# A change to a kernel

A Trainium2 kernel in raw Bass. Each change is traced through the code before it is run; then its result is given, and at the end why.

## The inputs

From the reference program:

~~~python
kernel_name = 'mk_adj_preln_d1_adj_r2_0ad647'
_drawn_inputs = setup_inputs
def setup_inputs(seed: int=0):
    np.random.seed(seed)
    _w = jnp.asarray
    def _rec_inputs():
        import jax
        import jax.numpy as jnp
        _gk = jax.random.key(seed)
        x = 7.22e-05 + 1 * jax.random.normal(jax.random.fold_in(_gk, 1), (64, 128, 1024), jnp.float32)
        _a = jax.random.bernoulli(jax.random.fold_in(_gk, 2), 0.0625, (128, 128))
        _a = jnp.logical_or(_a, jnp.swapaxes(_a, -1, -2))
        _a = jnp.logical_or(_a, jnp.eye(128, dtype=bool))
        _af = _a.astype(jnp.float32)
        _af = _af * jax.random.uniform(jax.random.fold_in(_gk, 3), (128, 128), jnp.float32, 0.05, 0.27663)
        adj = _af
        return (x, adj)
    x, adj = _rec_inputs()
    def _L0_gnn_setup():
        import jax, jax.numpy as jnp
        import numpy as np
        N, B, T = (1024, 16, 128)
        key = jax.random.key(seed)
        k1, k2, k3, k4 = jax.random.split(key, 4)
        x = jax.random.normal(k1, (B, T, N), dtype=jnp.float32)
        weight = jax.random.normal(k2, (T, T), dtype=jnp.float32) * (1.0 / np.sqrt(T))
        bias = jax.random.normal(k3, (T,), dtype=jnp.float32) * 0.01
        u = jax.random.uniform(k4, (N * N, 2), dtype=jnp.float32, minval=1e-06, maxval=1.0 - 1e-06)
        gumbel = -jnp.log(-jnp.log(u))
        return {'x': x, 'weight': weight, 'bias': bias, 'gumbel': gumbel}
    _L0_gnn_all = _L0_gnn_setup()
    _L0_gnn_in = {k: v for k, v in _L0_gnn_all.items() if k in ('bias', 'gumbel')}
    del _L0_gnn_all
    return {'x': x, 'adj': adj, 'L0_gnn_bias': _L0_gnn_in['bias'], 'L0_gnn_gumbel': _L0_gnn_in['gumbel']}
def setup_inputs(seed=0):
    import zlib
    import numpy as np
    out = dict(_drawn_inputs(seed))
    spreads = {}
    factors = {'L0_gnn_bias': 8.0, 'L0_gnn_gumbel': 12.466}
    for name, (base, spread) in spreads.items():
        noise = np.random.default_rng([zlib.crc32(name.encode()), seed]).standard_normal(out[name].shape)
        drawn = base * np.exp(spread * noise) if base else spread * noise
        out[name] = jnp.asarray(drawn.astype(out[name].dtype))
    for name, factor in factors.items():
        out[name] = (out[name] * factor).astype(out[name].dtype)
    return out
~~~

## The kernel

This version passes the check below. Parts that the changes do not touch are left out, as marked.

~~~python
from contextlib import ExitStack
import concourse.bass as bass
from concourse import mybir
FP32 = mybir.dt.float32
BF16 = mybir.dt.bfloat16
ALU = mybir.AluOpType
ACT = mybir.ActivationFunctionType
AX_X = mybir.AxisListType.X
RMAX = bass.bass_isa.ReduceOp.max
def gnn_kernel(nc, x, weight, bias, gumbel, out):
    B, T, N = x.shape
    C = N // 128
    HALF = 512
    PAIRS = B // 2
    EPS = 1e-5
    GROUP = 4
    ROUNDS = PAIRS // GROUP
    KEPT = 2 * ROUNDS
    XPAIRS = 8
    PROD = 7
    FOLD = 6
    gum = gumbel.rearrange("(c p d) k -> c p (d k)", c=C, p=128)
    bias_col = bias.rearrange("(p a) -> p a", a=1)
    ctx = ExitStack()
    with ctx:
        def sb(name, shape, dt=FP32):
            return ctx.enter_context(nc.sbuf_tensor(name, shape, dt))
        def sem(name):
            return ctx.enter_context(nc.semaphore(name))
        ident = sb("ident", [128, 128])
        identb = sb("identb", [128, 128], BF16)
        ones = sb("ones", [128, 128])
        w_sb = sb("w_sb", [128, T])
        bias_sb = sb("bias_sb", [128, 1])
        eps_sb = sb("eps_sb", [128, 1])
# ... lines 36 to 43 stand in the diff
        wide = sb("wide", [128, N])
        kept = sb("kept", [128, KEPT, N])
        region1 = sb("region1", [128, XPAIRS * 2 * N])
        xin = region1[:, :].rearrange("p (s b n) -> p s b n", s=XPAIRS, b=2)
        sim = region1[:, 0:4 * N].rearrange("p (s n) -> p s n", s=4)
        dis = region1[:, 4 * N:8 * N].rearrange("p (s n) -> p s n", s=4)
        graph = region1[:, 0:C * N].rearrange("p (c n) -> p c n", c=C)
        squares = region1[:, C * N:(C + 2) * N].rearrange("p (s n) -> p s n", s=2)
        masks = region1[:, (C + 2) * N:(C + 3) * N].bitcast(BF16).rearrange("p (s n) -> p s n", s=2)
        KC = C // 2
        b11, b21 = graph[:, 0:KC, 0:HALF], graph[:, KC:C, 0:HALF]
        b12, b22 = graph[:, 0:KC, HALF:N], graph[:, KC:C, HALF:N]
        t1 = b12
        t2, t3, t4 = (region1[:, C * N + f * KC * HALF:C * N + (f + 1) * KC * HALF].rearrange("p (c n) -> p c n", c=KC)
                      for f in range(3))
        region2 = sb("region2", [128, 16 * N])
        h1 = region2[:, 0:4 * N].rearrange("p (s n) -> p s n", s=4)
        adj = region2[:, 8 * N:12 * N].bitcast(BF16).rearrange("p (c n) -> p c n", c=C)
        nmask = region2[:, 12 * N:16 * N].bitcast(BF16).rearrange("p (c n) -> p c n", c=C)
        gin = [region2[:, f * N:(f + 2) * N].rearrange("p (n k) -> p n k", k=2) for f in (4, 6, 12, 14, 0, 2)]
        GSLOTS = len(gin)
        x2 = region2[:, 0:4 * N].rearrange("p (s b n) -> p s b n", s=2, b=2)
        h2 = region2[:, 4 * N:6 * N].rearrange("p (b n) -> p b n", b=2)
        xw = region2[:, 6 * N:10 * N].rearrange("p (s b c o) -> p s b c o", s=2, b=2, c=C)
# ... lines 68 to 73 stand in the diff
        s_const = sem("s_const")
        s_in = sem("s_in")
        s_x = [sem(f"s_x{k}") for k in range(XPAIRS)]
# ... lines 77 to 83 stand in the diff
        s_odd = sem("s_odd")
        s_hw = sem("s_hw")
        s_kept = sem("s_kept")
        s_dve = sem("s_dve")
        s_sum = sem("s_sum")
        s_sq = sem("s_sq")
        s_col = sem("s_col")
        s_guard = sem("s_guard")
        s_root = sem("s_root")
        s_diag = sem("s_diag")
        s_rep = sem("s_rep")
        s_unit = sem("s_unit")
        s_g = [sem(f"s_g{k}") for k in range(GSLOTS)]
        s_dot = sem("s_dot")
        s_sim = sem("s_sim")
        s_dis = sem("s_dis")
        s_score0 = sem("s_score0")
        s_score1 = sem("s_score1")
        s_adj = sem("s_adj")
        s_tr = sem("s_tr")
        s_sym = sem("s_sym")
        s_nm = sem("s_nm")
        s_cnt = sem("s_cnt")
        s_pmax = sem("s_pmax")
        s_gmax = sem("s_gmax")
        s_com = sem("s_com")
        s_csq = sem("s_csq")
# ... lines 111 to 118 stand in the diff
        s_xw = sem("s_xw")
        s_comb = sem("s_comb")
        s_prod = sem("s_prod")
        s_p1 = sem("s_p1")
        s_fold = sem("s_fold")
        s_y = sem("s_y")
        s_st = [sem(f"s_st{k}") for k in range(2)]
        block = ctx.enter_context(nc.Block())
        def wait(eng, s, value):
            if not isinstance(value, int) or value > 0:
                eng.wait_ge(s, value)
        def rounds_to_last(eng, count, body):
            body(0)
            with eng.Fori(1, count - 1) as r:
                body(r)
            body(count - 1)
        def rounds(eng, count, body):
            body(0)
            with eng.Fori(1, count) as r:
                body(r)
        def blk(j):
            return slice(128 * j, 128 * j + 128)
        def half(j):
            return slice(HALF * j, HALF * j + HALF)
        PSUM3 = (0, 2, 6)
        @block.sync
        def _(sp):
            sp.dma_start(w_sb[:, :], weight).then_inc(s_in, 16)
            sp.dma_start(bias_sb[:, :], bias_col).then_inc(s_in, 16)
            def load_pairs(r):
                for k in range(XPAIRS):
                    wait(sp, s_h, (r - 1) * (2 * XPAIRS) + 2 * k + 2)
                    sp.dma_start(xin[:, k, :, :],
                                 x[bass.ds(r * (2 * XPAIRS) + 2 * k, 2), :, :].rearrange("b t n -> t b n")
                                 ).then_inc(s_x[k], 16)
            rounds(sp, PAIRS // XPAIRS, load_pairs)
            for i in range(C):
                if 4 <= i < GSLOTS:
                    sp.wait_ge(s_even, PAIRS)
                    sp.wait_ge(s_odd, PAIRS)
# ... lines 159 to 162 left out
            def load_pair(k, pair):
                sp.dma_start(x2[:, k % 2, :, :], x[bass.ds(pair * 2, 2), :, :].rearrange("b t n -> t b n")
                             ).then_inc(s_x2[k % 2], 16)
            load_pair(0, 0)
            load_pair(1, 1)
            def stores(q):
                for k in range(GROUP):
                    pair = q * GROUP + k
                    for b in (1, 0):
                        sp.wait_ge(s_fold, pair * FOLD + (FOLD - b))
                        sp.dma_start(out[bass.ds(pair * 2 + b, 1), :, :].rearrange("a t n -> t (a n)"),
                                     x2[:, k % 2, b, :]).then_inc(s_st[k % 2], 16)
                    if not (isinstance(q, int) and q == ROUNDS - 1 and k >= GROUP - 2):
                        sp.wait_ge(s_st[k % 2], q * (GROUP * 16) + (k // 2 + 1) * 32)
                        load_pair(k, pair + 2)
            rounds_to_last(sp, ROUNDS, stores)
            for slot in range(2):
                sp.wait_ge(s_st[slot], 16 * PAIRS)
        @block.gpsimd
        def _(pool):
            pool.memset(ones[:, :], 1.0).then_inc(s_const, 1)
            pool.memset(eps_sb[:, :], EPS).then_inc(s_const, 1)
            pool.memset(hsum[:, :], 0.0).then_inc(s_const, 1)
            pool.wait_ge(s_const, 3)
            pool.affine_select(out=ident[:, :], in_=ones[:, :], compare_op=ALU.is_equal, fill=0.0, base=0,
                               pattern=[[-1, 128]], channel_multiplier=1).then_inc(s_const, 1)
            pool.wait_ge(s_const, 4)
            pool.tensor_copy(identb[:, :], ident[:, :]).then_inc(s_const, 1)
            def add_even(r):
                for k in range(XPAIRS):
                    pair = r * XPAIRS + k
                    pool.wait_ge(s_h, pair * 2 + 1)
                    wait(pool, s_even, pair)
                    pool.tensor_tensor(hsum[:, :], hsum[:, :], h1[:, 2 * (k % 2), :], ALU.add).then_inc(s_even, 1)
            rounds(pool, PAIRS // XPAIRS, add_even)
            for i in range(C):
                pool.wait_ge(s_dis, i + 1)
                pool.wait_ge(s_g[i % GSLOTS], 16 * (i // GSLOTS + 1))
                pool.tensor_tensor(dis[:, i % 4, :], dis[:, i % 4, :], gin[i % GSLOTS][:, :, 1], ALU.add
# ... lines 202 to 213 stand in the diff
                    pool.wait_ge(s_x2[slot], q * (GROUP * 8) + (k // 2 + 1) * 16)
                    for b, f, step, u in ((0, 1, 1, fold[:, 1, :]), (1, 0, 1, fold[:, 1, :]), (1, 1, 2, fold3)):
                        pool.wait_ge(s_fold, pair * FOLD + step)
                        pool.tensor_tensor(x2[:, slot, b, half(f)], x2[:, slot, b, half(f)], u, ALU.add
                                           ).then_inc(s_y, 1)
            rounds(pool, ROUNDS, add_x)
        @block.scalar
        def _(act):
# ... lines 222 to 228 stand in the diff
                wait(act, s_even, pair - 1)
                wait(act, s_odd, pair - 1)
                for b in range(2):
                    n = pair * 2 + b
                    act.activation(h1[:, 2 * (k % 2) + b, :], xin[:, k % XPAIRS, b, :], ACT.Relu,
                                   bias=shift[:, bass.ds(n, 1)], scale=rstd[:, bass.ds(n, 1)]).then_inc(s_h, 1)
            def first(r):
# ... lines 236 to 250 stand in the diff
            act.wait_ge(s_guard, 1)
            act.activation(node[:, 1, :], node[:, 0, :], ACT.Sqrt).then_inc(s_root, 1)
            for i in range(C):
                act.wait_ge(s_dot, i + 1)
                if i >= 4:
                    act.wait_ge(s_adj, i - 3)
                act.activation(sim[:, i % 4, :], bank(PSUM3[i % 3], 2), ACT.Copy, scale=0.5, bias=0.5
                               ).then_inc(s_sim, 1)
                act.wait_ge(s_sim, i + 1)
                act.activation(dis[:, i % 4, :], sim[:, i % 4, :], ACT.Copy, scale=-1.0, bias=1.0).then_inc(s_dis, 1)
            for i in range(C):
                act.wait_ge(s_nm, i + 1)
                if i >= 2:
# ... lines 264 to 275 stand in the diff
                    if k == 0:
                        act.activation(to.rearrange("p (a n) -> p a n", a=1), kept[:, bass.ds(q * 2 + b, 1), :],
                                       ACT.Copy).then_inc(s_xw, 1)
                    else:
                        act.wait_ge(s_hw2, q * (2 * GROUP - 2) + 2 * k + b - 1)
                        act.activation(to, bank(4 + 2 * b, 2), ACT.Copy).then_inc(s_xw, 1)
            act.wait_ge(s_adj, C)
# ... lines 283 to 302 stand in the diff
                        take(0, q + 1)
            rounds_to_last(act, ROUNDS, second)
        @block.vector
# ... lines 306 to 353 stand in the diff
                ins.then_inc(s_dve, 1)
                dve.wait_ge(s_dve, chain[0])
            def inverse_root(n, scale):
                dve.wait_ge(s_root, n)
                step(dve.reciprocal(node[:, 2, :], node[:, 1, :]))
                step(dve.tensor_tensor(node[:, 3, :], node[:, 2, :], node[:, 2, :], ALU.mult))
                step(dve.tensor_tensor(node[:, 4, :], node[:, 3, :], node[:, 0, :], ALU.mult))
                step(dve.tensor_scalar(node[:, 3, :], node[:, 4, :], -0.5, 1.5, ALU.mult, ALU.add))
                step(dve.scalar_tensor_tensor(out=node[:, 5, :], in0=node[:, 3, :], scalar=scale, in1=node[:, 2, :],
# ... lines 363 to 370 stand in the diff
            dve.wait_ge(s_col, 1)
# ... lines 372 to 379 stand in the diff
                dve.tensor_tensor(sim[:, i % 4, :], sim[:, i % 4, :], gin[i % GSLOTS][:, :, 0], ALU.add
                                  ).then_inc(s_score0, 1)
            score0(0)
            for i in range(C):
                if i + 1 < C:
                    score0(i + 1)
                dve.wait_ge(s_score0, i + 1)
                dve.wait_ge(s_score1, i + 1)
                dve.tensor_tensor(adj[:, i, :], sim[:, i % 4, :], dis[:, i % 4, :], ALU.is_gt).then_inc(s_adj, 1)
            for i in range(C):
                dve.wait_ge(s_tr, i + 1)
                dve.tensor_tensor(nmask[:, i, :], ps[:, 4 + i % 2, :].bitcast(BF16), adj[:, i, :], ALU.max
                                  ).then_inc(s_sym, 1)
                dve.wait_ge(s_sym, i + 1)
# ... lines 394 to 437 stand in the diff
                s1, s2, s3, s4 = (sums[:, k % 2, c, :, :] for c in range(4))
                dve.wait_ge(s_xw, pair * 2 + 2)
                dve.tensor_tensor(s1, a21, a22, ALU.add).then_inc(s_comb, 1)
                dve.tensor_tensor(s3, a11, a21, ALU.subtract).then_inc(s_comb, 1)
                dve.wait_ge(s_comb, pair * 4 + 1)
# ... lines 443 to 458 stand in the diff
                    def result(b, f, product, bank_):
                        dve.wait_ge(s_prod, pair * PROD + product)
                        dve.tensor_tensor(x2[:, slot, b, half(f)], bank_, x2[:, slot, b, half(f)], ALU.add
                                          ).then_inc(s_fold, 1)
                    dve.wait_ge(s_y, pair * 3 + 3)
                    result(1, 1, 4, bank_d)
                    dve.wait_ge(s_prod, pair * PROD + 5)
                    dve.scalar_tensor_tensor(out=x2[:, slot, 0, half(0)], in0=bank_a, scalar=bias_sb[:, :],
                                             in1=x2[:, slot, 0, half(0)], op0=ALU.add, op1=ALU.add
                                             ).then_inc(s_fold, 1)
                    if k + 1 < GROUP:
                        combine(k + 1, pair + 1)
                    elif not (isinstance(q, int) and q == ROUNDS - 1):
# ... lines 472 to 478 stand in the diff
            pe.wait_ge(s_const, 5)
            pe.wait_ge(s_in, 32)
            def times_weight(h, first_bank):
                for c in range(C):
                    last = pe.matmul(ps[:, first_bank + c // 4, blk(c % 4)], h[:, blk(c)], w_sb[:, :],
                                     start=True, stop=True)
                return last
            def first(r):
                for k in range(XPAIRS):
                    pair = r * XPAIRS + k
                    if k % 4 == 0:
                        for b in range(2):
                            n = r * 4 + k // 4 * 2 + b
                            pe.wait_ge(s_h, pair * 2 + b + 1)
                            wait(pe, s_kept, n - 1)
                            times_weight(h1[:, 2 * (k % 2) + b, :], 2 + 2 * b).then_inc(s_hw, 1)
                    pe.wait_ge(s_h, pair * 2 + 2)
                    for f in range(2):
                        last = pe.matmul(ps[:, f, :], ident[:, :], h1[:, 2 * (k % 2) + 1, half(f)],
                                         start=isinstance(r, int) and k == 0, stop=True, skip_group_check=True)
                    last.then_inc(s_odd, 1)
            rounds(pe, PAIRS // XPAIRS, first)
            def column_sums(b):
# ... lines 502 to 518 stand in the diff
                for f in range(2):
                    last = pe.matmul(ps[:, PSUM3[i % 3] + f, :], hsum[:, blk(i)], hsum[:, half(f)],
                                     start=True, stop=True)
                last.then_inc(s_dot, 1)
            pe.wait_ge(s_adj, C)
            for i in range(C):
                if i >= 2:
                    pe.wait_ge(s_sym, i - 1)
                for j in range(C):
                    last = pe.transpose(ps[:, 4 + i % 2, :].bitcast(BF16)[:, blk(j)], adj[:, j, blk(i)], identb[:, :])
                last.then_inc(s_tr, 1)
            for i in range(C):
                if i >= 3:
                    pe.wait_ge(s_csq, i - 2)
                for k in range(C):
                    if i == 0:
                        pe.wait_ge(s_nm, k + 1)
                    for f in range(2):
# ... lines 537 to 591 stand in the diff
_INS = ["x", "adj", "L0_gnn_bias", "L0_gnn_gumbel"]
def kernel(**inputs):
    import numpy as _np
    import concourse.bacc as _bacc
    from concourse import mybir as _mybir
    from concourse.bass_utils import run_bass_kernel_spmd as _run
    nc = _bacc.Bacc("TRN2", target_bir_lowering=False, num_devices=1)
    arrays, args = {}, []
    for name in _INS:
        a = _np.ascontiguousarray(inputs[name])
        arrays[f"in_{name}"] = a
        args.append(nc.dram_tensor(f"in_{name}", a.shape, _mybir.dt.from_np(a.dtype), kind="ExternalInput").ap())
    shape = arrays["in_x"].shape
    args.append(nc.dram_tensor("out_0", shape, FP32, kind="ExternalOutput").ap())
    gnn_kernel(nc, *args)
    r = _run(nc, [arrays], core_ids=[0])
    return r.results[0]["out_0"]
~~~

## The check

Each version is built for the chip and then run in the instruction-level simulator with its race detector on. The run must end, and the outputs must be finite and agree with the reference within bounds. A version can fail by a data race, a semaphore race, a deadlock, NaN or inf, wrong values, a read of memory that it has not written, or a refusal by the build. The simulator fills memory that was never written with NaN and refuses most reads of bytes that still belong to an earlier tile.

## Change 1, to the kernel above

~~~diff
--- before.py
+++ after.py
@@ -36,8 +36,8 @@
         rstd = sb("rstd", [128, B])
         shift = sb("shift", [128, B])
         stats = sb("stats", [128, 2, 2, 12])
-        mv = sb("mv", [128, 2, 2, 2])
-        small = sb("small", [128, 2, 6, 2])
+        mv = sb("mv", [128, 4, 2, 2])
+        small = sb("small", [128, 4, 5, 2])
         node = sb("node", [128, 10, C])
         dmax = sb("dmax", [128, 4])
         hsum = sb("hsum", [128, N])
@@ -68,6 +68,7 @@
         sums = region2[:, 10 * N:14 * N].rearrange("p (s k c o) -> p s k c o", s=2, k=4, c=KC)
         fold = wide[:, :].rearrange("p (k n) -> p k n", k=2)
         fold3 = hsum[:, 0:HALF]
+        columns = hsum[:, HALF:N]
         ps = ctx.enter_context(nc.psum_tensor("ps", [128, 8, HALF], FP32))
         def bank(k, n=1):
             return ps[:, k:k + n, :].rearrange("p k n -> p (k n)")
@@ -77,7 +78,11 @@
         s_bn = sem("s_bn")
         s_mv = sem("s_mv")
         s_std = sem("s_std")
-        s_newton = sem("s_newton")
+        s_inv = sem("s_inv")
+        s_inv2 = sem("s_inv2")
+        s_tv = sem("s_tv")
+        s_cor = sem("s_cor")
+        s_rstd = sem("s_rstd")
         s_row = sem("s_row")
         s_h = sem("s_h")
         s_even = sem("s_even")
@@ -111,8 +116,16 @@
         s_mask = sem("s_mask")
         s_edge = sem("s_edge")
         s_colsum = sem("s_colsum")
-        s_wn = sem("s_wn")
-        s_half = sem("s_half")
+        s_rows = sem("s_rows")
+        s_repc = sem("s_repc")
+        s_b21r = sem("s_b21r")
+        s_b11 = sem("s_b11")
+        s_b2 = sem("s_b2")
+        s_t3 = sem("s_t3")
+        s_t1 = sem("s_t1")
+        s_t2 = sem("s_t2")
+        s_b21 = sem("s_b21")
+        s_t4 = sem("s_t4")
         s_x2 = [sem(f"s_x2{k}") for k in range(2)]
         s_h2 = sem("s_h2")
         s_hw2 = sem("s_hw2")
@@ -202,12 +215,23 @@
                                    ).then_inc(s_score1, 1)
             pool.wait_ge(s_pmax, 1)
             pool.partition_all_reduce(dmax[:, 1:2], dmax[:, 0:1], 128, RMAX).then_inc(s_gmax, 1)
-            for i in range(1, C - 1):
+            for i in range(1, C - 2):
                 pool.wait_ge(s_edge, i + 1)
                 if i > 1:
                     pool.wait_ge(s_colsum, i - 1)
                 pool.tensor_tensor(wide[:, :], graph[:, 0, :] if i == 1 else wide[:, :], graph[:, i, :], ALU.add
                                    ).then_inc(s_colsum, 1)
+            for i in range(KC):
+                pool.wait_ge(s_b11, i + 1)
+                pool.wait_ge(s_t3, i + 1)
+                pool.tensor_tensor(t2[:, i, :], t3[:, i, :], b11[:, i, :], ALU.add).then_inc(s_t2, 1)
+            for i in range(KC):
+                pool.wait_ge(s_b21r, i + 1)
+                pool.tensor_tensor(b21[:, i, :], b21[:, i, :], columns, ALU.mult).then_inc(s_b21, 1)
+            for i in range(KC):
+                pool.wait_ge(s_t2, i + 1)
+                pool.wait_ge(s_b21, i + 1)
+                pool.tensor_tensor(t4[:, i, :], b21[:, i, :], t2[:, i, :], ALU.subtract).then_inc(s_t4, 1)
             def add_x(q):
                 for k in range(GROUP):
                     pair, slot = q * GROUP + k, k % 2
@@ -222,7 +246,7 @@
             act.wait_ge(s_const, 2)
             def std(k, pair):
                 act.wait_ge(s_mv, pair + 1)
-                act.activation(small[:, k % 2, 0, :], mv[:, k % 2, :, 1], ACT.Sqrt, bias=eps_sb[:, :]
+                act.activation(small[:, k % 4, 0, :], mv[:, k % 4, :, 1], ACT.Sqrt, bias=eps_sb[:, :]
                                ).then_inc(s_std, 1)
             def relu(k, pair):
                 act.wait_ge(s_row, pair + 1)
@@ -236,15 +260,16 @@
                 for k in range(XPAIRS):
                     pair = r * XPAIRS + k
                     std(k, pair)
-                    if k or not isinstance(r, int):
-                        relu((k - 1) % XPAIRS, pair - 1)
-                    if k % 4 == 2:
+                    if k >= 2 or not isinstance(r, int):
+                        relu((k - 2) % XPAIRS, pair - 2)
+                    if k % 4 == 3:
                         for b in range(2):
                             n = r * 4 + k // 4 * 2 + b
                             act.wait_ge(s_hw, n + 1)
                             act.activation(kept[:, bass.ds(n, 1), :], bank(2 + 2 * b, 2).rearrange("p (a n) -> p a n", a=1),
                                            ACT.Copy).then_inc(s_kept, 1)
             rounds(act, PAIRS // XPAIRS, first)
+            relu(XPAIRS - 2, PAIRS - 2)
             relu(XPAIRS - 1, PAIRS - 1)
             act.wait_ge(s_sum, 1)
             act.activation(wide[:, :], hsum[:, :], ACT.Square, scale=1.0 / B).then_inc(s_sq, 1)
@@ -264,12 +289,20 @@
                     act.wait_ge(s_cnt, i - 1)
                 act.activation(squares[:, i % 2, :], nmask[:, i, :], ACT.Copy, accum_out=node[:, 6, i:i + 1]
                                ).then_inc(s_cnt, 1)
+            def h_of_pair(k, pair):
+                for b in range(2):
+                    n = pair * 2 + b
+                    act.activation(h2[:, b, :], x2[:, k % 2, b, :], ACT.Relu,
+                                   bias=shift[:, bass.ds(n, 1)], scale=rstd[:, bass.ds(n, 1)]).then_inc(s_h2, 1)
             act.wait_ge(s_cnt, C)
             for i in range(C):
                 act.wait_ge(s_com, i + 1)
                 if i >= 2:
                     act.wait_ge(s_edge, i - 1)
                 act.activation(squares[:, i % 2, :], bank(PSUM3[i % 3], 2), ACT.Square).then_inc(s_csq, 1)
+                if i == C // 2:
+                    act.wait_ge(s_x2[1], 16)
+                    h_of_pair(1, 1)
             def take(k, q):
                 for b in range(2):
                     to = xw[:, k % 2, b, :, :].rearrange("p c o -> p (c o)")
@@ -283,20 +316,22 @@
             take(0, 0)
             act.wait_ge(s_guard, 2)
             act.activation(node[:, 1, :], node[:, 0, :], ACT.Sqrt).then_inc(s_root, 1)
+            act.wait_ge(s_rep, 3)
+            act.activation(columns, ps[:, 2, :], ACT.Copy).then_inc(s_repc, 1)
+            act.wait_ge(s_rows, 1)
+            for i in range(KC, C):
+                act.activation(graph[:, i, 0:HALF], graph[:, i, 0:HALF], ACT.Copy, scale=node[:, 9, i:i + 1]
+                               ).then_inc(s_b21r, 1)
             def second(q):
                 for k in range(GROUP):
                     pair = q * GROUP + k
                     act.wait_ge(s_prod, pair * PROD + 1)
                     wait(act, s_fold, pair * FOLD - FOLD + 1)
                     act.activation(fold[:, 0, :], ps[:, 0, :], ACT.Identity, bias=bias_sb[:, :]).then_inc(s_p1, 1)
-                    if k + 1 < GROUP:
+                    if k + 1 < GROUP and not (isinstance(q, int) and q == k == 0):
                         act.wait_ge(s_x2[(k + 1) % 2], q * (GROUP * 8) + ((k + 1) // 2 + 1) * 16)
                         wait(act, s_hw2, q * (2 * GROUP - 2) + 2 * k)
-                        for b in range(2):
-                            n = pair * 2 + 2 + b
-                            act.activation(h2[:, b, :], x2[:, (k + 1) % 2, b, :], ACT.Relu,
-                                           bias=shift[:, bass.ds(n, 1)], scale=rstd[:, bass.ds(n, 1)]
-                                           ).then_inc(s_h2, 1)
+                        h_of_pair(k + 1, pair + 1)
                     if k + 1 < GROUP:
                         take(k + 1, q)
                     elif not (isinstance(q, int) and q == ROUNDS - 1):
@@ -306,48 +341,79 @@
         def _(dve):
             dve.wait_ge(s_const, 5)
             dve.wait_ge(s_in, 32)
-            def newton(k, pair):
-                root, inv, inv2, t, u = (small[:, k % 2, c, :] for c in range(5))
-                mean, var = mv[:, k % 2, :, 0], mv[:, k % 2, :, 1]
+            def rows(k):
+                return (*(small[:, k % 4, c, :] for c in range(5)), mv[:, k % 4, :, 0], mv[:, k % 4, :, 1])
+            def aggregate(k):
+                for b in range(2):
+                    last = dve.bn_aggr(mv[:, k % 4, b, :], stats[:, k % 2, b, :])
+                last.then_inc(s_mv, 1)
+            def invert(k, pair):
+                std_, inv, *_ = rows(k)
+                dve.wait_ge(s_std, pair + 1)
+                dve.reciprocal(inv, std_).then_inc(s_inv, 1)
+            def square(k, pair):
+                _, inv, inv2, *_ = rows(k)
+                dve.wait_ge(s_inv, pair + 1)
+                dve.tensor_tensor(inv2, inv, inv, ALU.mult).then_inc(s_inv2, 1)
+            def times_var(k, pair):
+                _, _, inv2, t, _, _, var = rows(k)
+                dve.wait_ge(s_inv2, pair + 1)
+                dve.scalar_tensor_tensor(out=t, in0=var, scalar=EPS, in1=inv2, op0=ALU.add, op1=ALU.mult
+                                         ).then_inc(s_tv, 1)
+            def correction(k, pair):
+                _, _, _, t, u, *_ = rows(k)
+                dve.wait_ge(s_tv, pair + 1)
+                dve.tensor_scalar(u, t, -0.5, 1.5, ALU.mult, ALU.add).then_inc(s_cor, 1)
+            def set_rstd(k, pair):
+                _, inv, _, _, u, *_ = rows(k)
+                dve.wait_ge(s_cor, pair + 1)
+                dve.tensor_tensor(rstd[:, bass.ds(pair * 2, 2)], u, inv, ALU.mult).then_inc(s_rstd, 1)
+            def set_shift(k, pair):
+                mean = rows(k)[5]
                 here = bass.ds(pair * 2, 2)
-                dve.wait_ge(s_std, pair + 1)
-                dve.reciprocal(inv, root).then_inc(s_newton, 1)
-                yield
-                dve.wait_ge(s_newton, pair * 5 + 1)
-                dve.tensor_tensor(inv2, inv, inv, ALU.mult).then_inc(s_newton, 1)
-                yield
-                dve.wait_ge(s_newton, pair * 5 + 2)
-                dve.scalar_tensor_tensor(out=t, in0=var, scalar=EPS, in1=inv2, op0=ALU.add, op1=ALU.mult
-                                         ).then_inc(s_newton, 1)
-                yield
-                dve.wait_ge(s_newton, pair * 5 + 3)
-                dve.tensor_scalar(u, t, -0.5, 1.5, ALU.mult, ALU.add).then_inc(s_newton, 1)
-                yield
-                dve.wait_ge(s_newton, pair * 5 + 4)
-                dve.tensor_tensor(rstd[:, here], u, inv, ALU.mult).then_inc(s_newton, 1)
-                dve.wait_ge(s_newton, pair * 5 + 5)
+                dve.wait_ge(s_rstd, pair + 1)
                 dve.scalar_tensor_tensor(out=shift[:, here], in0=mean, scalar=-1.0, in1=rstd[:, here],
                                          op0=ALU.mult, op1=ALU.mult).then_inc(s_row, 1)
-                yield
             def first(r):
                 for k in range(XPAIRS):
                     pair = r * XPAIRS + k
-                    before = newton((k - 1) % XPAIRS, pair - 1) if k or not isinstance(r, int) else iter(())
+                    one_before = k >= 1 or not isinstance(r, int)
+                    two_before = k >= 2 or not isinstance(r, int)
+                    def long_step(c):
+                        b, f = divmod(c, 2)
+                        return dve.bn_stats(stats[:, k % 2, b, 6 * f:6 * f + 6], xin[:, k, b, half(f)])
                     dve.wait_ge(s_x[k], (r + 1) * 16)
-                    for b in range(2):
-                        for f in range(2):
-                            last = dve.bn_stats(stats[:, k % 2, b, 6 * f:6 * f + 6], xin[:, k, b, half(f)])
-                            if b == f == 1:
-                                last.then_inc(s_bn, 1)
-                                dve.wait_ge(s_bn, pair + 1)
-                            next(before, None)
-                    next(before, None)
-                    for b in range(2):
-                        last = dve.bn_aggr(mv[:, k % 2, b, :], stats[:, k % 2, b, :])
-                    last.then_inc(s_mv, 1)
+                    long_step(0)
+                    if one_before:
+                        dve.wait_ge(s_bn, pair)
+                        if two_before:
+                            times_var(k - 2, pair - 2)
+                        aggregate(k - 1)
+                    long_step(1)
+                    if two_before:
+                        correction(k - 2, pair - 2)
+                    long_step(2)
+                    if one_before:
+                        invert(k - 1, pair - 1)
+                    if two_before:
+                        set_rstd(k - 2, pair - 2)
+                    long_step(3).then_inc(s_bn, 1)
+                    if one_before:
+                        square(k - 1, pair - 1)
+                    if two_before:
+                        set_shift(k - 2, pair - 2)
             rounds(dve, PAIRS // XPAIRS, first)
-            for _ in newton(XPAIRS - 1, PAIRS - 1):
-                pass
+            dve.wait_ge(s_bn, PAIRS)
+            aggregate(PAIRS - 1)
+            one, two = PAIRS - 1, PAIRS - 2
+            times_var(two, two)
+            correction(two, two)
+            invert(one, one)
+            set_rstd(two, two)
+            square(one, one)
+            set_shift(two, two)
+            for small_step in (times_var, correction, set_rstd, set_shift):
+                small_step(one, one)
             chain = [0]
             def step(ins):
                 chain[0] += 1
@@ -363,8 +429,8 @@
                                               op0=ALU.mult, op1=ALU.mult))
             def diagonal():
                 for j in range(C):
-                    last = dve.tensor_scalar(wide[:, blk(j)], ident[:, :], node[:, 5, j:j + 1], None, ALU.mult)
-                last.then_inc(s_diag, 1)
+                    dve.tensor_scalar(wide[:, blk(j)], ident[:, :], node[:, 5, j:j + 1], None, ALU.mult
+                                      ).then_inc(s_diag, 1)
             dve.wait_ge(s_odd, PAIRS)
             dve.wait_ge(s_even, PAIRS)
             dve.tensor_tensor(hsum[:, :], bank(0, 2), hsum[:, :], ALU.add).then_inc(s_sum, 1)
@@ -372,8 +438,9 @@
             dve.tensor_scalar(node[:, 0, :], ps[:, 2, 0:C], 1e-24, None, ALU.max).then_inc(s_guard, 1)
             inverse_root(1, 1.0 / B)
             diagonal()
-            dve.wait_ge(s_rep, 1)
-            dve.tensor_tensor(hsum[:, :], bank(4, 2), hsum[:, :], ALU.mult).then_inc(s_unit, 1)
+            for f in range(2):
+                dve.wait_ge(s_rep, f + 1)
+                dve.tensor_tensor(hsum[:, half(f)], ps[:, 4 + f, :], hsum[:, half(f)], ALU.mult).then_inc(s_unit, 1)
             def score0(i):
                 dve.wait_ge(s_dis, i + 1)
                 dve.wait_ge(s_g[i % GSLOTS], 16 * (i // GSLOTS + 1))
@@ -394,44 +461,6 @@
                 dve.tensor_tensor(nmask[:, i, blk(i)], nmask[:, i, blk(i)], identb[:, :], ALU.max).then_inc(s_nm, 1)
             dve.wait_ge(s_cnt, C)
             dve.reduce_max(dmax[:, 0:1], node[:, 6, :], AX_X).then_inc(s_pmax, 1)
-            def mask(i):
-                dve.wait_ge(s_csq, i + 1)
-                dve.scalar_tensor_tensor(out=masks[:, i % 2, 0:N], in0=squares[:, i % 2, :], scalar=1.0,
-                                         in1=adj[:, i, :], op0=ALU.is_gt, op1=ALU.mult).then_inc(s_mask, 1)
-            mask(0)
-            for i in range(C):
-                if i + 1 < C:
-                    mask(i + 1)
-                dve.wait_ge(s_mask, i + 1)
-                dve.tensor_tensor(graph[:, i, :], squares[:, i % 2, :], masks[:, i % 2, 0:N], ALU.mult
-                                  ).then_inc(s_edge, 1)
-            dve.wait_ge(s_gmax, 1)
-            step(dve.reciprocal(dmax[:, 2:3], dmax[:, 1:2]))
-            dve.wait_ge(s_col, 2)
-            step(dve.tensor_scalar(node[:, 7, :], ps[:, 4, 0:C], dmax[:, 2:3], None, ALU.mult))
-            dve.tensor_scalar(node[:, 0, :], node[:, 7, :], 1e-6, None, ALU.max).then_inc(s_guard, 1)
-            step(dve.tensor_scalar(node[:, 8, :], node[:, 7, :], 0.0, None, ALU.is_gt))
-            inverse_root(2, 1.0)
-            step(dve.tensor_tensor(node[:, 5, :], node[:, 5, :], node[:, 8, :], ALU.mult))
-            dve.tensor_scalar(node[:, 9, :], node[:, 5, :], dmax[:, 2:3], None, ALU.mult)
-            diagonal()
-            dve.wait_ge(s_diag, 2)
-            dve.wait_ge(s_rep, 2)
-            for f, first_chunk in ((0, 0), (1, 0), (1, KC), (0, KC)):
-                for i in range(first_chunk, first_chunk + KC):
-                    dve.scalar_tensor_tensor(out=graph[:, i, half(f)], in0=graph[:, i, half(f)],
-                                             scalar=node[:, 9, i:i + 1], in1=ps[:, 6 + f, :],
-                                             op0=ALU.mult, op1=ALU.mult).then_inc(s_wn, 1)
-                if (f, first_chunk) == (1, KC):
-                    dve.wait_ge(s_wn, 3 * KC)
-                    dve.tensor_tensor(t3, b22, b12, ALU.subtract).then_inc(s_half, 1)
-                    dve.wait_ge(s_half, 1)
-                    dve.tensor_tensor(t1, b12, b11, ALU.subtract).then_inc(s_half, 1)
-                    dve.wait_ge(s_half, 2)
-                    dve.tensor_tensor(t2, b22, t1, ALU.subtract).then_inc(s_half, 1)
-            dve.wait_ge(s_wn, 4 * KC)
-            dve.wait_ge(s_half, 3)
-            dve.tensor_tensor(t4, b21, t2, ALU.subtract).then_inc(s_half, 1)
             def combine(k, pair):
                 a11, a12 = xw[:, k % 2, 0, 0:KC, :], xw[:, k % 2, 0, KC:C, :]
                 a21, a22 = xw[:, k % 2, 1, 0:KC, :], xw[:, k % 2, 1, KC:C, :]
@@ -443,16 +472,54 @@
                 dve.tensor_tensor(s2, s1, a11, ALU.subtract).then_inc(s_comb, 1)
                 dve.wait_ge(s_comb, pair * 4 + 3)
                 dve.tensor_tensor(s4, a12, s2, ALU.subtract).then_inc(s_comb, 1)
+            def mask(i):
+                dve.wait_ge(s_csq, i + 1)
+                dve.scalar_tensor_tensor(out=masks[:, i % 2, 0:N], in0=squares[:, i % 2, :], scalar=1.0,
+                                         in1=adj[:, i, :], op0=ALU.is_gt, op1=ALU.mult).then_inc(s_mask, 1)
+            mask(0)
+            for i in range(C):
+                if i + 1 < C:
+                    mask(i + 1)
+                dve.wait_ge(s_mask, i + 1)
+                dve.tensor_tensor(graph[:, i, :], squares[:, i % 2, :], masks[:, i % 2, 0:N], ALU.mult
+                                  ).then_inc(s_edge, 1)
+            combine(0, 0)
+            dve.wait_ge(s_gmax, 1)
+            step(dve.reciprocal(dmax[:, 2:3], dmax[:, 1:2]))
+            dve.wait_ge(s_col, 2)
+            step(dve.tensor_scalar(node[:, 7, :], ps[:, 0, 0:C], dmax[:, 2:3], None, ALU.mult))
+            dve.tensor_scalar(node[:, 0, :], node[:, 7, :], 1e-6, None, ALU.max).then_inc(s_guard, 1)
+            step(dve.tensor_scalar(node[:, 8, :], node[:, 7, :], 0.0, None, ALU.is_gt))
+            inverse_root(2, 1.0)
+            step(dve.tensor_tensor(node[:, 5, :], node[:, 5, :], node[:, 8, :], ALU.mult))
+            dve.tensor_scalar(node[:, 9, :], node[:, 5, :], dmax[:, 2:3], None, ALU.mult).then_inc(s_rows, 1)
+            diagonal()
+            dve.wait_ge(s_rows, 1)
+            def scaled(i, f, factors):
+                return dve.scalar_tensor_tensor(out=graph[:, i, half(f)], in0=graph[:, i, half(f)],
+                                                scalar=node[:, 9, i:i + 1], in1=factors, op0=ALU.mult, op1=ALU.mult)
+            dve.wait_ge(s_repc, 1)
+            for i in range(KC):
+                scaled(i, 0, columns).then_inc(s_b11, 1)
+            dve.wait_ge(s_rep, 4)
+            for i in range(KC):
+                scaled(i, 1, ps[:, 3, :]).then_inc(s_b2, 1)
+                scaled(KC + i, 1, ps[:, 3, :]).then_inc(s_b2, 1)
+                dve.wait_ge(s_b2, 2 * i + 2)
+                dve.tensor_tensor(t3[:, i, :], b22[:, i, :], b12[:, i, :], ALU.subtract).then_inc(s_t3, 1)
+            for i in range(KC):
+                dve.wait_ge(s_t3, i + 1)
+                dve.wait_ge(s_b11, i + 1)
+                dve.tensor_tensor(t1[:, i, :], b12[:, i, :], b11[:, i, :], ALU.subtract).then_inc(s_t1, 1)
             def second(q):
                 for k in range(GROUP):
                     pair, slot = q * GROUP + k, k % 2
                     bank_a, bank_b, bank_c, bank_d = (ps[:, c, :] for c in range(4))
                     u2 = fold[:, 1, :]
                     dve.wait_ge(s_p1, pair + 1)
-                    dve.wait_ge(s_prod, pair * PROD + 2)
+                    dve.wait_ge(s_prod, pair * PROD + 3)
                     wait(dve, s_y, pair * 3 - 1)
                     dve.tensor_tensor(u2, bank_b, fold[:, 0, :], ALU.add).then_inc(s_fold, 1)
-                    dve.wait_ge(s_prod, pair * PROD + 3)
                     dve.wait_ge(s_fold, pair * FOLD + 1)
                     wait(dve, s_y, pair * 3)
                     dve.tensor_tensor(fold3, bank_c, u2, ALU.add).then_inc(s_fold, 1)
@@ -472,7 +539,6 @@
                         combine(0, pair + 1)
                     result(1, 0, 6, bank_c)
                     result(0, 1, 7, bank_d)
-            combine(0, 0)
             rounds_to_last(dve, ROUNDS, second)
         @block.tensor
         def _(pe):
@@ -502,17 +568,18 @@
                 for j in range(C):
                     last = pe.matmul(ps[:, b, j:j + 1], wide[:, blk(j)], ones[:, 0:1], start=True, stop=True)
                 last.then_inc(s_col, 1)
-            def replicate(first_bank):
+            def replicate(first_bank, before):
                 for j in range(C):
+                    pe.wait_ge(s_diag, before + j + 1)
                     last = pe.matmul(ps[:, first_bank + j // 4, blk(j % 4)], ones[:, :], wide[:, blk(j)],
                                      start=True, stop=True)
-                last.then_inc(s_rep, 1)
+                    if j % 4 == 3:
+                        last.then_inc(s_rep, 1)
             pe.wait_ge(s_kept, KEPT)
             pe.wait_ge(s_sq, 1)
             column_sums(2)
-            pe.wait_ge(s_diag, 1)
-            replicate(4)
-            pe.wait_ge(s_unit, 1)
+            replicate(4, 0)
+            pe.wait_ge(s_unit, 2)
             for i in range(C):
                 if i >= 3:
                     pe.wait_ge(s_sim, i - 2)
@@ -537,55 +604,53 @@
                         last = pe.matmul(ps[:, PSUM3[i % 3] + f, :], nmask[:, k, blk(i)], nmask[:, k, half(f)],
                                          start=k == 0, stop=k == C - 1)
                 last.then_inc(s_com, 1)
-            pe.wait_ge(s_colsum, C - 2)
-            for j in range(C):
-                pe.matmul(ps[:, 4, j:j + 1], wide[:, blk(j)], ones[:, 0:1], start=j == 0, stop=True,
-                          skip_group_check=True)
-            pe.wait_ge(s_edge, C)
-            for j in range(C):
-                last = pe.matmul(ps[:, 4, j:j + 1], graph[:, C - 1, blk(j)], ones[:, 0:1], start=False, stop=True,
-                                 skip_group_check=True)
+            pe.wait_ge(s_csq, C - 2)
+            for b in range(2):
+                pe.wait_ge(s_h2, b + 1)
+                times_weight(h2[:, b, :], 4 + 2 * b).then_inc(s_hw2, 1)
+            pe.wait_ge(s_csq, C - 1)
+            pe.wait_ge(s_colsum, C - 3)
+            for part, source in enumerate((wide[:, :], graph[:, C - 2, :], graph[:, C - 1, :])):
+                if part:
+                    pe.wait_ge(s_edge, C - 2 + part)
+                for j in range(C):
+                    last = pe.matmul(ps[:, 0, j:j + 1], source[:, blk(j)], ones[:, 0:1],
+                                     start=part == j == 0, stop=True, skip_group_check=True)
             last.then_inc(s_col, 1)
-            pe.wait_ge(s_diag, 2)
-            replicate(6)
-            def product(a, b_, bank_, onto):
+            pe.wait_ge(s_csq, C)
+            replicate(2, C)
+            def product(a, b_, bank_, onto, made=None):
                 for c in range(KC):
+                    if made:
+                        pe.wait_ge(made, c + 1)
                     last = pe.matmul(ps[:, bank_, :], a[:, c, :], b_[:, c, :], start=not onto and c == 0,
                                      stop=c == KC - 1, skip_group_check=True)
                 last.then_inc(s_prod, 1)
             def second(q):
                 for k in range(GROUP):
                     pair, slot = q * GROUP + k, k % 2
-                    start = isinstance(q, int) and q == 0 and k == 0
+                    start = isinstance(q, int) and q == k == 0
                     a11, a12, a22 = (xw[:, slot, b, c:c + KC, :] for b, c in ((0, 0), (0, KC), (1, KC)))
                     s1, s2, s3, s4 = (sums[:, slot, c, :, :] for c in range(4))
                     pe.wait_ge(s_xw, pair * 2 + 2)
+                    wait(pe, s_fold, pair * FOLD - 2)
+                    product(a11, b11, 0, False, start and s_b11)
+                    pe.wait_ge(s_comb, pair * 4 + 4)
+                    wait(pe, s_fold, pair * FOLD - 1)
                     if start:
-                        pe.wait_ge(s_wn, KC)
-                    wait(pe, s_fold, pair * FOLD - 2)
-                    product(a11, b11, 0, False)
-                    pe.wait_ge(s_comb, pair * 4 + 4)
-                    if start:
-                        pe.wait_ge(s_half, 3)
-                    product(s2, t2, 1, False)
-                    wait(pe, s_fold, pair * FOLD - 1)
-                    product(s3, t3, 2, False)
-                    if k + 1 < GROUP:
-                        if start:
-                            pe.wait_ge(s_wn, 4 * KC)
+                        pe.wait_ge(s_b2, 2 * KC)
+                    product(s3, t3, 2, False, start and s_t3)
+                    product(s2, t2, 1, False, start and s_t2)
+                    if k + 1 < GROUP and not start:
                         for b in range(2):
                             pe.wait_ge(s_h2, q * (2 * GROUP - 2) + 2 * k + b + 1)
                             times_weight(h2[:, b, :], 4 + 2 * b).then_inc(s_hw2, 1)
                     wait(pe, s_fold, pair * FOLD)
-                    product(s1, t1, 3, False)
+                    product(s1, t1, 3, False, start and s_t1)
                     pe.wait_ge(s_p1, pair + 1)
-                    if start:
-                        pe.wait_ge(s_wn, 4 * KC)
-                    product(a12, b21, 0, True)
+                    product(a12, b21, 0, True, start and s_b21)
                     pe.wait_ge(s_fold, pair * FOLD + 2)
-                    if start:
-                        pe.wait_ge(s_half, 4)
-                    product(a22, t4, 2, True)
+                    product(a22, t4, 2, True, start and s_t4)
                     pe.wait_ge(s_fold, pair * FOLD + 3)
                     product(s4, b22, 3, True)
             rounds_to_last(pe, ROUNDS, second)
~~~

### Trace

1. Hunks in order.
 - `mv` and `small` get four slots; `small` drops row 5. `columns = hsum[:, HALF:N]` is new.
 - Semaphores: s_newton, s_wn, s_half go; s_inv, s_inv2, s_tv, s_cor, s_rstd, s_rows, s_repc, s_b21r, s_b11, s_b2, s_t3, s_t1, s_t2, s_b21, s_t4 come.
 - Pool: column sum stops at chunk 5; it now makes t2, b21, t4.
 - ACT: relu lags two pairs, `kept` copies move to k%4==3, h2 of pair 1 moves into the square loop, `columns` and the b21 row scaling are added.
 - DVE: statistics pipeline in six pieces, diagonal counts per block, hsum scaled by halves, `combine(0, 0)` earlier, new graph scaling.
 - PE: replicate by block, early `times_weight`, column sums in bank 0, replicas in banks 2 and 3, products 2 and 3 swapped.

2. Space. region1, region2 and kept take 65536 bytes each, hsum and wide 8192 together: 204800. The constants take 1792, rstd and shift 512, stats 192, mv 64, small 160, node 320, dmax 16, bias and eps 8. The total is 207864, under about 212,800. Rows of `small` used are 0..4, so five suffice.

3. Statistics slots. At r=1, k=0, `aggregate(k - 1)` has k=-1, giving mv slot 3 and stats slot 1; pair 7 used k=7, slots 3 and 1. `times_var(k - 2)` gives slot 2, as for pair 6. `dve.wait_ge(s_bn, pair)` at pair 8 sees eight increments, the last from pair 7's `long_step(3)`. After the loop pair 31 uses 31%4=3, matching k=7.

4. Can a slot be overwritten early? std(j) writes root slot j%4 after `s_mv` j+1, signalled at DVE iteration j+1, long past invert(j-4) at iteration j-3. aggregate(j) overwrites mv of pair j-4, whose shift was set at iteration j-2 and whose std was waited for. Each small step waits on its producer's own count: s_inv, s_inv2, s_tv, s_cor, s_rstd, so same-engine reads are ordered.

5. Does the two-pair lag cycle? ACT iteration j blocks on aggregate(j), in DVE iteration j+1, which needs xin of pair j+1. That load waits for relu(j-7), done at ACT iteration j-5. DVE iteration j+1 waits `s_std` j+1 for invert(j) only after aggregate(j). At the end, std(31) is released by the aggregate after the loop, then relu(30) and relu(31) run. `kept`: at k=3 pair 0 has been through relu at k=2; PE at k=4 wants s_kept 1 and 2, given at k=3. No cycle.

6. Diagonal and replicas. s_diag reaches 8, then 16; PE waits 1..8 and 9..16. s_rep gives 1, 2 then 3, 4. DVE reads bank 4 while PE writes bank 5, and ACT reads bank 2 while PE writes bank 3. The Trainium skill's PSUM page makes a collision a matter of bank × quadrant, so distinct banks are clear. PE reads hsum after s_unit 2, both halves.

7. Common-neighbour banks: i=5 uses 6-7, i=6 uses 0-1, i=7 uses 2-3. PE waits s_csq 6 before writing 4-7, s_csq 7 before bank 0, s_csq 8 before 2-3. Banks 4-5 held transposes; PE had waited s_nm 8, after the last DVE read. Each reuse has its reader finished.

8. Column sums. Pool adds chunks 1..5 to 0, five increments, and PE waits `C - 3` = 5. Part 1 waits s_edge 7 for chunk 6, part 2 s_edge 8 for chunk 7. One start clears bank 0's bits; the page on PSUM says later matmuls without it overwrite clear columns and add to set ones. DVE now reads `ps[:, 0, 0:C]`, the same bank.

9. Early h2. ACT at i=4 waits `s_x2[1]` 16, then writes region2 4N..6N, which was gin[0], last used at i=6. ACT had waited s_nm, later on DVE than both scores of all chunks. x2 slot 1 is 2N..4N, gin[5]. The guard before the first x2 loads stands in left-out SP lines; the printed dependencies give no cycle. s_h2 reaches 2, s_hw2 2; take(1, 0) wants 1 and 2; pair 2 uses h2 counts 3 and 4 at q=0, k=1. Banks 4-7 are left alone until take(1, 0).

10. `combine(0, 0)` writes sums slot 0, 10N..12N, over adj chunks 4..7. The last mask is complete (s_mask 8 waited) and PE's transposes ended earlier. take(0, 0) precedes ACT's `s_guard` 2 wait, so s_xw 2 arrives and no cycle forms. take(1, 0) covers adj chunks 0..3 only after s_guard 2.

11. Graph halves. t2 was b22-(b12-b11), now t3+b11: equal. t1 overwrites b12 after s_t3, when t3 has read it; Pool's t2 reads t3, not b12. t2 lies on squares and t3 begins on masks; both readers were DVE, before s_b11. ACT scales b21 rows after s_rows, by which time column sums are over. Does Pool have an order with `columns`? It waits s_b11, which DVE raises after s_repc. t4 waits s_t2 and s_b21. The ACT scale is a [128,1] operand, which the ScalarE page permits, and all Pool operands are SBUF.

12. hsum's second half: its last PE readers precede s_adj 8. fold3 takes the first half only. ACT's fold write on wide follows s_prod 1, issued after replication in PE order, and matmuls complete in order.

13. Products. Wait totals are b11 4, b2 8, t3 4, t2 4, t1 4, b21 4, t4 4. The second product is now bank 2, the third bank 1; DVE waits s_prod +3 before reading either. Bank 2 reuse waits s_fold 6p-1, the fifth result of the previous pair, and bank 1 follows it. Bank 3's first product waits s_t1, after all DVE scaling reads of bank 3. Pool reaches t4 before add_x, and PE's t4 product needs s_fold 2, which needs only s_prod 3 and s_p1. The chain ends.

14. Weighing: no fault is found. The riskiest new access is ACT's early h2 write with PE's early use of banks 4-7, closed by the s_nm waits and `pe.wait_ge(s_csq, C - 2)`. The forecast is a pass, with residual doubt in the left-out SP lines.

Verdict before the run: it passes the check (chance of passing: 86 in 100).

### Result

The version passed the check.

## Why change 1 passed

A near version failed with a data race:

~~~text
RaceCondition: Single-core race (core 0)
WRITE(mv) without proper synchronization with prior op READ(mv) which is DVE instruction #24, but this WRITE is only synchronized with DVE instructions through #23.
Prior Instruction I-1333 : DVE TensorScalarPtr wait:S[s_rstd]>=1 out=[dt.float32@shift_set:[[64, 128], [1, 2]]] in=[dt.float32@mv_set:[[8, 128], [2, 2]], -1, dt.float32@rstd_set:[[64, 128], [1, 2]]] op0=AluOpType.mult reverse0=False op1=AluOpType.mult reverse1=False apply_transpose=False is_tensor_scalar_addr=False is_scalar_tensor_tensor=True is_tensor_tensor_scan=False negate_second_output=False  update:S[s_row]++1
[cut]
~~~

From that version to this one:

~~~diff
--- before.py
+++ after.py
@@ -37,6 +37,6 @@
         shift = sb("shift", [128, B])
         stats = sb("stats", [128, 2, 2, 12])
-        mv = sb("mv", [128, 2, 2, 2])
-        small = sb("small", [128, 2, 6, 2])
+        mv = sb("mv", [128, 4, 2, 2])
+        small = sb("small", [128, 4, 5, 2])
         node = sb("node", [128, 10, C])
         dmax = sb("dmax", [128, 4])
@@ -247,5 +247,5 @@
             def std(k, pair):
                 act.wait_ge(s_mv, pair + 1)
-                act.activation(small[:, k % 2, 0, :], mv[:, k % 2, :, 1], ACT.Sqrt, bias=eps_sb[:, :]
+                act.activation(small[:, k % 4, 0, :], mv[:, k % 4, :, 1], ACT.Sqrt, bias=eps_sb[:, :]
                                ).then_inc(s_std, 1)
             def relu(k, pair):
@@ -343,8 +343,8 @@
             dve.wait_ge(s_in, 32)
             def rows(k):
-                return (*(small[:, k % 2, c, :] for c in range(5)), mv[:, k % 2, :, 0], mv[:, k % 2, :, 1])
+                return (*(small[:, k % 4, c, :] for c in range(5)), mv[:, k % 4, :, 0], mv[:, k % 4, :, 1])
             def aggregate(k):
                 for b in range(2):
-                    last = dve.bn_aggr(mv[:, k % 2, b, :], stats[:, k % 2, b, :])
+                    last = dve.bn_aggr(mv[:, k % 4, b, :], stats[:, k % 2, b, :])
                 last.then_inc(s_mv, 1)
             def invert(k, pair):
@@ -388,30 +388,31 @@
                         dve.wait_ge(s_bn, pair)
                         if two_before:
-                            times_var(k, pair - 2)
+                            times_var(k - 2, pair - 2)
                         aggregate(k - 1)
                     long_step(1)
                     if two_before:
-                        correction(k, pair - 2)
+                        correction(k - 2, pair - 2)
                     long_step(2)
                     if one_before:
                         invert(k - 1, pair - 1)
                     if two_before:
-                        set_rstd(k, pair - 2)
+                        set_rstd(k - 2, pair - 2)
                     long_step(3).then_inc(s_bn, 1)
                     if one_before:
                         square(k - 1, pair - 1)
                     if two_before:
-                        set_shift(k, pair - 2)
+                        set_shift(k - 2, pair - 2)
             rounds(dve, PAIRS // XPAIRS, first)
             dve.wait_ge(s_bn, PAIRS)
             aggregate(PAIRS - 1)
-            times_var(0, PAIRS - 2)
-            correction(0, PAIRS - 2)
-            invert(1, PAIRS - 1)
-            set_rstd(0, PAIRS - 2)
-            square(1, PAIRS - 1)
-            set_shift(0, PAIRS - 2)
+            one, two = PAIRS - 1, PAIRS - 2
+            times_var(two, two)
+            correction(two, two)
+            invert(one, one)
+            set_rstd(two, two)
+            square(one, one)
+            set_shift(two, two)
             for small_step in (times_var, correction, set_rstd, set_shift):
-                small_step(1, PAIRS - 1)
+                small_step(one, one)
             chain = [0]
             def step(ins):
~~~

The deciding rule comes from the message. A DVE write over bytes an earlier DVE instruction read must be ordered by a wait or an explicit drain that covers that read, and issue order is not accepted.

In the near version `mv` has two slots, so `aggregate(2)` at pair 3 overwrites pair 0's mean. DVE instruction #24 is `set_shift(0)`: pairs 0, 1 and 2 issue 4, 8 and 12 vector instructions after the initial waits, and it is the last. It waits `S[s_rstd]>=1`. Before `aggregate(2)` the latest covering wait is `times_var`'s `dve.wait_ge(s_inv2, pair + 1)`, met by `square(1)`, which is #23. `dve.wait_ge(s_bn, pair)` reaches only `long_step(3)`, earlier still. Nothing on the DVE waits for `s_row`.

With `mv = sb("mv", [128, 4, 2, 2])`, `aggregate(j)` overwrites pair j-4. Its `set_shift` ended iteration j-2, and iteration j+1 waits for `long_step(3)` of iteration j, issued later. The VectorE queue is FIFO, so that wait covers the read.

`small` gets the same four slots. The arguments `k - 2`, and `one` and `two` after the loop, keep each pair's slot index consistent modulo 4. Whether the two-slot overwrite would harm a chip is not run.

The trace in hindsight. The forecast was right. Step 4 decided it: it names the mean of pair j-4, last read at iteration j-2, before `aggregate(j)` at iteration j+1. It gives only the distance, though, and does not name the `s_bn` or `s_inv2` wait that covers that last read. Step 14 ranks the early h2 write as riskiest, while the near version broke on `mv`. Recounting gives 207864 bytes, five column-sum increments, and `s_prod` + 3 before both bank reads. The pass settles, for the simulator, the doubt in steps 9 and 14 about the left-out SP lines.

To carry over. When a software pipeline is deepened by one stage, find for each rotating slot its last read, and check that a wait or an explicit drain before the next write of that slot covers that very read, even when both run on the Vector engine.
